# A change to a kernel

A Trainium2 kernel in raw Bass. Each change is traced through the code before it is run; then its result is given, and at the end why.

## The inputs

From the reference program:

~~~python
kernel_name = 'mk_gnn_resnorm_d2_gnn_r8_f12e94'
~~~

The reference program's inputs, by name, type and shape:

~~~text
x: float32 [12500, 256]
src: int32 [200000]
dst: int32 [200000]
L0_gnn_W1: float32 [256, 256]
L0_gnn_att_src1: float32 [1, 4, 64]
L0_gnn_att_dst1: float32 [1, 4, 64]
L0_gnn_b1: float32 [256]
L0_gnn_W2: float32 [256, 256]
L0_gnn_att_src2: float32 [1, 4, 64]
L0_gnn_att_dst2: float32 [1, 4, 64]
L0_gnn_b2: float32 [256]
L1_gnn_W_lin: float32 [256, 256]
L1_gnn_b_lin: float32 [256]
L1_gnn_W_gat: float32 [256, 256]
L1_gnn_attn_l: float32 [8, 32]
L1_gnn_attn_r: float32 [8, 32]
L1_gnn_gat_bias: float32 [256]
~~~

## The kernel

This version passes the check below. Parts that the changes do not touch are left out, as marked.

~~~python
import itertools
import concourse.bass as bass
from concourse import mybir
from contextlib import ExitStack
F32 = mybir.dt.float32
BF16 = mybir.dt.bfloat16
I32 = mybir.dt.int32
ALU = mybir.AluOpType
ACT = mybir.ActivationFunctionType
AX = mybir.AxisListType
ENG = mybir.EngineType
P = 128
N_NODES = 12500
N_EDGES = 200000
D = 256
G = 16
TILES = -(-N_EDGES // (P * G)) * G
WINDOWS = TILES // G
BLOCKS = -(-N_NODES // P)
PLACES = BLOCKS + 1
NODES_PAD = BLOCKS * P
REAL_TILES = -(-N_EDGES // P)
EDGES_PAD = TILES * P
SG = -(-TILES // P)
LAST_TILES = REAL_TILES - (WINDOWS - 1) * G
ROWS = SG * P
LONG = (WINDOWS - 1) * G + ROWS
WINDOW_ENDS = 6
BEGIN_AT = TILES
NATURAL_AT = BEGIN_AT + 8
OFF_W = NATURAL_AT + PLACES + 5
EXTRAS = 3
SLOTS = G + EXTRAS
ACC_W = D + 8
ADS_W = 24
MASKS = 4
BUFS, TURNS = 3, 2
UNROLL = BUFS * TURNS
CHUNK, INPUTS = 7, 3
REGIONS = 4
SPREAD = REGIONS - 1
BANK = 512
AT_LAST, AT_CODE, AT_SRC, COL_W = SLOTS, SLOTS + G, SLOTS + 2 * G, SLOTS + 3 * G
KINDS = 3
FOLD_PART, BIAS2_PART, BIAS1_PART = D, 2 * D + 2 * 8, 3 * D + 2 * 8
PARTS_W = BIAS1_PART + D + 2 * 4
BACK, PASS_W = 2 * G, KINDS * G
REGION_ROW, AD_ROW, WINDOW_ROW = 0, 32, 64
W_FLAG, W_AD, W_TILE, W_OWN, W_BACK, W_FLAG2, WIN = 4, 5, 8, 11, 12, 14, 16
FAR = 32768.0
PASSES_AT, TABLES_AT, TURN_AT, FOLD_AT, BIAS_AT, LATER_AT = 42, 60, 76, 84, 90, 4
BIG = 1e30
SLOPE = 0.2
OUT_SLOPE = 0.01
EPS = 1e-5
def build_program(nc, t):
    top = ExitStack()
    def sbuf(stack, name, shape, dtype):
        return stack.enter_context(nc.sbuf_tensor(name, shape, dtype))
    def psum(stack, name, shape, dtype=F32):
        return stack.enter_context(nc.psum_tensor(name, shape, dtype))
    def sem(name):
        return top.enter_context(nc.semaphore(name))
    table = [nc.dram_tensor(f"table{L}", (NODES_PAD, D + H), F32).ap() for L, H in enumerate((4, 4, 8))]
    turned_dram = nc.dram_tensor("turned", (BLOCKS, P, D), F32).ap()
    rel_dram = nc.dram_tensor("rel_rows", (ROWS // G, SLOTS * P), BF16).ap()
    mask_dram = nc.dram_tensor("mask_rows", (ROWS, MASKS * P), BF16).ap()
    col_dram = nc.dram_tensor("edge_cols", (P, WINDOWS * COL_W), F32).ap()
    pass_dram = nc.dram_tensor("pass_rows", (ROWS // G, PASS_W), BF16).ap()
    win_dram = nc.dram_tensor("window_rows", (WINDOWS, WIN), I32).ap()
    folded_dram = [nc.dram_tensor(f"folded{L}", (P, 2 * (D + 2 * H)), F32).ap() for L, H in ((1, 4), (2, 8))]
    parts_dram = nc.dram_tensor("bias_parts", (2 * 32 + 1, PARTS_W), BF16).ap()
    acc = sbuf(top, "acc", [P, (PLACES + SPREAD) * ACC_W], F32)
    ident = sbuf(top, "ident", [P, P], F32)
    iota_d = sbuf(top, "iota_d", [P, P], F32)
    off_row = sbuf(top, "off_row", [WINDOW_ROW + 1, OFF_W], I32)
# ... lines 77 to 83 left out
    def link_on(engine, s, start=0):
        n = [start]
        def link(ins):
            n[0] += 1
            ins.then_inc(s, 1)
            engine.wait_ge(s, n[0])
        link.n = n
        return link
    def words(engine, row, start, n, most):
        return nc.values_load_multi_w_load_instructions(
            off_row[row:row + 1, bass.ds(start, n)], engines=[engine.engine], min_val=0, max_val=most,
            skip_runtime_bounds_check_because="the tables clamp the block and the tile")[1]
# ... lines 96 to 100 left out
    N_TABLES = (6 + P // G) * 16
    def tile_tables(ph):
        o = 0
        def scratch(n):
            nonlocal o
            o += n
            assert o <= (PLACES + SPREAD) * ACC_W
            return acc[:, o - n:o]
# ... lines 109 to 149 left out
        B_TILE, B_WINDOW, B_WORD, B_BLOCK, B_NODE, B_WRAP, B_WRAP_PREV, B_WRAP_NEXT = range(8)
# ... lines 151 to 158 left out
        def begin_of(engine):
            tile, = words(engine, WINDOW_ROW, BEGIN_AT, 1, (WINDOWS - 1) * G)
            window, = words(engine, WINDOW_ROW, BEGIN_AT + 1, 1, WINDOWS - 1)
            return tile, window
        def start_choice(sp):
            sp.dma_start(window_blocks[:], t["window_first"].to_broadcast([P, WINDOWS])).then_inc(s_turn_at, 16)
        def start(sp):
            sp.wait_ge(s_turn_at, 17)
            tile, window = begin_of(sp)
            sp.dma_start(win_in, t["window_ends"][bass.ds(window, P), :]).then_inc(s_ends, 16)
            sp.dma_start(ends.rearrange("p (k t) -> p k t", k=2),
                         t["tile_ends"][:, :, bass.ds(tile, TILES)].to_broadcast([P, 2, TILES])).then_inc(s_ends, 16)
            sp.dma_start(edges, t["edge_rows"][bass.ds(tile, ROWS), :].rearrange("(j p) e -> p j e", p=P)).then_inc(s_rows, 16)
            for into_c, c in ((dst_c, 0), (next_c, 1), (src_c, 2)):
                sp.dma_start(into_c, t["edge_cols"][:, c, bass.ds(tile, TILES)]).then_inc(s_cols, 16)
        def on_pool(pool):
            nc.gpsimd.memset(ident[:], 0.0).then_inc(s_const, 1)
            pool.wait_ge(s_const, 1)
            nc.gpsimd.affine_select(out=ident[:], in_=ident[:], compare_op=ALU.not_equal, fill=1.0, base=0,
                                    pattern=[[-1, P]], channel_multiplier=1)
            nc.gpsimd.iota(iota_d[:], [[1, P]], 0, 0, allow_small_or_imprecise_dtypes=True)
# ... lines 180 to 371 left out
        def extra_columns(pe):
            pe.wait_ge(s_relx, 1)
            for e in range(EXTRAS):
                ins = nc.tensor.transpose(ps_c[:, e * P:(e + 1) * P], relx[:, e, :], ident[:])
            ins.then_inc(s_turnx, 1)
        def turned_passes(pe):
            pe.wait_ge(s_rowsout, 1)
            nc.tensor.transpose(ps_p[0:2 * SG, 0:P], passes[:], ident[:]).then_inc(s_turnp, 1)
        return start_choice, start, on_pool, on_dve, extra_columns, turned_passes, (ps_c, ps_p)
    as3 = as32[:].rearrange("p (b h) -> p b h", h=4)
    parts4 = ad_parts[:].rearrange("p (b h k) -> p b h k", h=8, k=3)
    HEADS = (4, 4, 8)
    CARRIED = (True, True, False)
    NODE_STAGES = ("w", "prep", "fold", "prep_pe", "prep_act", "chain", "merged", "v1", "v2", "value", "stats", "mean", "root",
                   "rinv", "shift", "node", "turned", "xT", "mm", "row", "att", "part", "scales")
    DEPTH = {"node": 8, "looprow": 3, "resrow": 8, "row": 3, "turned": 3}
    s = {n: sem("n_" + n) for n in NODE_STAGES}
    s_node, s_loop, s_res, s_row, s_out, s_rst = (
        [sem(f"n_dma_{n}{k}") for k in range(DEPTH[n.split("_")[0]])]
# ... lines 391 to 395 left out
    def clear_semaphores():
        with nc.Block() as block:
            @block.gpsimd
            def _(pool):
                for group in (per_layer, [*s.values(), *s_node, *s_loop, *s_res, *s_row, *s_out, *s_rst]):
                    first, last = group[0].num, group[-1].num
                    assert [x.num for x in group] == list(range(first, last + 1))
                    pool.sem_clear(range(first, last + 1))
    def first_columns(q, layer):
        for w in range(BUFS):
            q.dma_start(loaded[w][:], col_dram[:, w * COL_W:(w + 1) * COL_W]).then_inc(s_idx[layer][w], 16)
    def split_terms(link, rest, parts):
        for k in range(3):
            link(nc.vector.tensor_copy(parts[:, :, :, k], rest))
            if k < 2:
                link(nc.vector.tensor_tensor(rest, rest, parts[:, :, :, k], ALU.subtract))
    def input_phase():
        after, HA, tag = 0, HEADS[0], "n0_"
        WA, WL = D + 2 * HEADS[0], D + 2 * HEADS[2]
        chunks = BLOCKS // CHUNK
        with ExitStack() as ph, nc.Block() as block:
# ... lines 417 to 439 left out
            N_CONST, N_LATER = 16 * 2, 16 * 9
            def moved(engine, sems, c):
                engine.wait_ge(sems[c % INPUTS], 16 * (c // INPUTS + 1))
            @block.sync
            def _(sp):
                def load_later():
                    sp.wait_ge(s["prep_pe"], 1)
                    with nc.allow_non_contiguous_dma(reason="a bias in columns, once"):
                        for L in (1, 2):
                            sp.dma_start(later[L - 1][:, :, 0:D], t[f"w{L}"].rearrange("(k p) n -> p k n", p=P)).then_inc(s_later, 16)
                            sp.dma_start(later_att[L - 1][:], t[f"att{L}"].rearrange("(o k) n -> o k n", o=1).to_broadcast([P, 2, D])
                                         ).then_inc(s_later, 16)
                        sp.dma_start(wlin, t["w_lin"].rearrange("(k p) n -> p k n", p=P)).then_inc(s_later, 16)
                        sp.dma_start(blin_col[:], t["b_lin"].rearrange("o (k p) -> p (o k)", p=P)).then_inc(s_later, 16)
                        sp.dma_start(bias_row[:, 0:D], t["b_lin"]).then_inc(s_later, 16)
                        sp.dma_start(bias_row[:, BIAS2_PART:BIAS2_PART + D], t["bias2"]).then_inc(s_later, 16)
                        sp.dma_start(bias_row[:, BIAS1_PART:BIAS1_PART + D], t["bias1"]).then_inc(s_later, 16)
                def load_chunk(c):
                    if c >= INPUTS:
                        sp.wait_ge(s["mm"], (c - INPUTS + 1) * CHUNK)
                    sp.dma_start(inputs[c % INPUTS][:], t["x_turned"][c]).then_inc(s_node[c % INPUTS], 16)
                def store_chunk(c):
                    sp.wait_ge(s["row"], (c + 1) * CHUNK)
                    sp.dma_start(table[after][c * CHUNK * P:(c + 1) * CHUNK * P, :].rearrange("(j p) n -> p j n", p=P),
                                 rows_out[c % INPUTS][:, :, 0:D + HA]).then_inc(s_row[c % INPUTS], 16)
# ... lines 465 to 504 left out
            def _(pool):
                tables_on_pool(pool)
            @block.vector
            def _(dve):
                link = link_on(dve, s["chain"])
                def fold(w, att, H):
                    for k in range(2):
                        link(nc.vector.tensor_tensor(prod, w[:, :, 0:D], att[:, k, :].unsqueeze(1).to_broadcast([P, 2, D]),
                                                     ALU.mult))
                        link(nc.vector.tensor_reduce(w[:, :, D + k * H:D + (k + 1) * H],
                                                     prod.rearrange("p k (h c) -> p k h c", c=D // H), AX.X, ALU.add))
# ... lines 516 to 548 left out
                split_terms(link, rest, parts4[:, :, 0:HA, :])
            @block.tensor
            def _(pe):
                pe.wait_ge(s["prep_pe"], 1)
                for b in range(BLOCKS):
# ... lines 554 to 558 left out
                    for k in range(2):
                        at = (k * CHUNK + j) * P
                        last = nc.tensor.matmul(pm[b % 5][:, 0:WA], inputs[c % INPUTS][:, at:at + P], wmat[:, k, :],
                                                start=k == 0, stop=k == 1)
                    last.then_inc(s["mm"], 1)
# ... lines 564 to 568 left out
                    if b == TURN_AT:
                        pe.wait_ge(s_later, N_LATER)
                        pe.wait_ge(s_colsout, 1)
                        for jc in range(2):
                            for kc in range(2):
                                last = nc.tensor.transpose(pw[jc][:, kc * P:(kc + 1) * P], wlin[:, kc, jc * P:(jc + 1) * P],
                                                           ident[:])
                            last.then_inc(s["fold"], 1)
                    if b == FOLD_AT:
                        pe.wait_ge(s["prep_pe"], 2)
                        for kc in range(2):
                            for jc in range(2):
                                last = nc.tensor.matmul(pw[kc][:, 0:WL], wlinT[:, jc, kc * P:(kc + 1) * P],
                                                        later[1][:, jc, :], start=jc == 0, stop=jc == 1)
                        last.then_inc(s["fold"], 1)
                    if b == BIAS_AT:
                        pe.wait_ge(s["prep_pe"], 3)
                        for jc in range(2):
                            last = nc.tensor.matmul(pw[0][0:1, 0:WL], blin_col[:, jc:jc + 1], later[1][:, jc, :],
                                                    start=jc == 0, stop=jc == 1)
                        last.then_inc(s["fold"], 1)
    STAGES = ("compact", "srcT", "onehotT", "onehot", "scan", "seg", "rowsum", "rowin", "carry", "colsum",
# ... lines 591 to 601 left out
    def edge_phase(L):
        H = HEADS[L]
        C = D // H
        HG = H * G
        MW = D + 2 * H if CARRIED[L] else D + H
        TW = D + H
        W0 = L * WINDOWS
        CARRY = TOPS = CARRIED[L]
        HA = HEADS[L + 1] if CARRY else None
        WA = D + 2 * HA if CARRY else None
        NORMED = L == 1
        N_LOAD = 16 * 3
        LINEAR = L == 2
        COLS_AT, MAT_AT = 256, 264
        s_gat = [sem(f"e{L}_gathered{k}") for k in range(BUFS)]
        tag = f"e{L}_"
        with ExitStack() as ph, nc.Block() as block:
# ... lines 619 to 676 left out
            far_nodes = p_pair[:, 2 * P:3 * P]
            p_small = psum(ph, tag + "p_small", [P, 512])
            p_node = psum(ph, tag + "p_node", [P, 512])
            TURNED_AT = (0, P + 3 * HG)
            flat = lambda a: a[:].rearrange("o h g -> o (h g)")
            def used(u, i, size, n=0):
                return i * (UNROLL // size) + (u - n) // size + 1
            def group_of(u, i, n):
                return i * TURNS + (u - n + 2) // BUFS
            def pair_of(u, i, n):
                return i * BUFS + (u - n + 1) // TURNS
            def finished(w, n):
                return not isinstance(w, int) or 1 <= w - n <= BLOCKS
            def place_of(engine, w, n):
                return w - n if isinstance(w, int) else engine.snap(w - n)
            def in_group(w, n):
                return min(BUFS, BLOCKS + 1 - (w - n)) if isinstance(w, int) else BUFS
            def walk(engine, body, unrolled=2):
                def at(w, u, i, first=False):
                    regs = {}
                    def ago(n):
                        if n not in regs:
                            count = w + (W0 + 1 - n)
                            regs[n] = count if isinstance(w, int) else engine.snap(count)
                        return regs[n]
                    if isinstance(w, int):
                        body(w, u, i, ago, first)
                    else:
                        body(w if engine is nc.gpsimd else engine.snap(w), u, i, ago, first)
# ... lines 706 to 712 left out
            def tiles_of(w):
                return LAST_TILES if isinstance(w, int) and w == WINDOWS - 1 else G
            def gathered(w, turns):
                return turns * (16 * G) - 16 * (G - tiles_of(w))
            def wait(engine, s, n):
                if not (isinstance(n, int) and n <= 0):
                    engine.wait_ge(s, n)
            def wait_apart(engine, s, n):
                if not (isinstance(n, int) and n <= 0):
                    engine.wait_ge(s, n)
                    engine.sem_inc(s_apart, 1)
            def count(engine, n):
                return n if isinstance(n, int) else engine.snap(n)
            def far_count(engine, w):
                return 0 if isinstance(w, int) and w == 0 else (w * (3 * PLACES) - PLACES if isinstance(w, int)
                                                                else engine.snap(w * (3 * PLACES) - PLACES))
            @block.gpsimd
            def _(pool):
                def body(w, u, i, ago, first):
                    k, turns = u % BUFS, used(u, i, BUFS)
                    pool.wait_ge(s_idx[L][k], count(pool, turns * 16))
                    wait_apart(pool, st["extras"], ago(BUFS))
                    for g in range(tiles_of(w)):
                        if g % 4 == 0:
                            wait_apart(pool, s_mm[g // 4], ago(BUFS))
                        pool.indirect_dma_start(rows[k][:, g, 0:TW], None, table[L],
                                                bass.IndirectOffsetOnAxis(ap=idx[k][:, g:g + 1], axis=0)
                                                ).then_inc(s_gat[k], 16)
                walk(pool, body)
# ... lines 742 to 744 left out
                def last_blocks(w, u, i):
                    r = u % TURNS
                    if finished(w, 6):
                        if finished(w, 7):
                            wait_apart(sp, s["mm"], place_of(sp, w, 7))
                        sp.dma_start(turned[:].rearrange("p k e -> p (k e)"),
                                     turned_dram[bass.ds(place_of(sp, w, 7), 1)].rearrange("o p e -> (o p) e")).then_inc(s_rst[r], 16)
                def store_block(w, u):
                    r = u % TURNS
                    if finished(w, 8):
                        natural, = words(sp, WINDOW_ROW, w + (NATURAL_AT - 8) if isinstance(w, int) else sp.snap(w + (NATURAL_AT - 8)), 1,
                                         NODES_PAD - P)
                        wait_apart(sp, s["node"], place_of(sp, w, 8))
                        sp.dma_start(t["out"][bass.ds(natural, P), :], summed[r][:]).then_inc(s_out[r], 16)
# ... lines 759 to 793 left out
                def body(w, u, i, ago, first):
                    k, two = u % BUFS, u % TURNS
                    if not (isinstance(w, int) and w < BUFS):
                        wait_apart(sp, st["cols"], ago(BUFS))
                        sp.dma_start(loaded[k][:], col_dram[:, bass.ds(w * COL_W, COL_W)]).then_inc(s_idx[L][k], 16)
                    if CARRY:
                        carried(w, u, i)
                    else:
                        last_blocks(w, u, i)
                    wait_apart(sp, st["lookup"], ago(TURNS))
                    sp.dma_start(onehotT[two][:], rel_dram[bass.ds(w, 1), :].to_broadcast([P, SLOTS * P])).then_inc(s_ld[two], 16)
                    wait_apart(sp, st["fdist"], ago(TURNS))
                    sp.dma_start(mask[two][0:HG, :, :].rearrange("p m e -> p (m e)"),
                                 mask_dram[bass.ds(w * G, G), :].unsqueeze(0).to_broadcast([H, G, MASKS * P])
                                 ).then_inc(s_ld[two], 16)
                    sp.dma_start(passes[two][:], pass_dram[bass.ds(w, 1), :].rearrange("o (d g) -> o d g", d=KINDS)
                                 .unsqueeze(2).to_broadcast([1, KINDS, H, G])).then_inc(s_ld[two], 16)
                    if LINEAR:
                        store_block(w, u)
# ... lines 813 to 829 left out
            def _(act):
# ... lines 831 to 833 left out
                def later_places(off):
                    wide = acc[:, bass.ds(off + ACC_W, SPREAD * ACC_W)] if not isinstance(off, int) else acc[:, off + ACC_W:off + (1 + SPREAD) * ACC_W]
                    return wide.rearrange("p (r k) -> p r k", k=ACC_W)[:, :, 0:MW]
                def spread(off, done):
                    act.wait_ge(s_mm[3], done)
                    nc.scalar.copy(later_places(off), banks[:, 1:REGIONS, 0:MW]).then_inc(st["spread"], 1)
                def prepare_sums(off, done):
                    act.wait_ge(s_ones, done)
                    nc.scalar.copy(banks[:, 0, 0:MW], zero_col.to_broadcast([P, MW]))
                    nc.scalar.copy(banks[:, 1:REGIONS, 0:MW], later_places(off)).then_inc(st["cleared"], 1)
                def lookup_rows(two, turns, done):
                    act.wait_ge(s_ld[two], count(act, turns * N_LOAD))
                    nc.scalar.activation(onehotT[two][:], onehotT[two][:], ACT.Square, bias=minus_pidx[:, 0:1]
                                         ).then_inc(st["square"], 1)
                    act.wait_ge(st["square"], done)
                    nc.scalar.activation(onehotT[two][:], onehotT[two][:], ACT.Relu, bias=one_col[:, 0:1], scale=-1.0
                                         ).then_inc(st["onehotT"], 1)
                def merge_exponentials():
                    act.wait_ge(s["merged"], 1)
                    nc.scalar.activation(halves[:], halves[:], ACT.Exp).then_inc(s["merged"], 1)
                def exponentials(n, group):
                    act.wait_ge(s["prep"], count(act, group))
                    pair = scales[:, :, 0:n, :]
                    nc.scalar.activation(pair, pair, ACT.Exp).then_inc(s["prep_act"], 1)
                def roots(j, r):
                    act.wait_ge(s["mean"], j)
                    nc.scalar.activation(root[:, r:r + 1], mv[:, r, 1:2], ACT.Ln, bias=eps_col[:, 0:1]).then_inc(s["root"], 1)
                    act.wait_ge(s["root"], j)
                    nc.scalar.activation(rinv[:, r:r + 1], root[:, r:r + 1], ACT.Exp, scale=-0.5).then_inc(s["rinv"], 1)
                def normalise(j, r):
                    act.wait_ge(s["shift"], j)
                    nc.scalar.activation(own_row[r][:], own_row[r][:], ACT.Identity, bias=shift[:, r:r + 1], scale=rinv[:, r:r + 1]
                                         ).then_inc(s["node"], 1)
                def table_row(w, u, i):
                    r, third = (u - 7) % TURNS, (u - 8) % BUFS
                    if finished(w, 9):
                        act.wait_ge(s_row[r], count(act, pair_of(u, i, 9) * 16))
                    if third == 0 and finished(w, 10):
                        act.wait_ge(s["att"], count(act, group_of(u, i, 10)))
                    act.wait_ge(s["mm"], place_of(act, w, 7))
                    nc.scalar.copy(scores[:, third, :], p_node[:, D:WA])
                    nc.scalar.copy(rows_out[r][:], p_node[:, 0:WA]).then_inc(s["row"], 1)
                def take_turned(w, u):
                    r = (u - 6) % TURNS
                    act.wait_ge(s["turned"], place_of(act, w, 6))
                    for c in range(2):
                        half, out = p_one[:, TURNED_AT[c]:TURNED_AT[c] + P], turned_x[r][:, c * P:(c + 1) * P]
                        if NORMED:
                            last = nc.scalar.copy(out, half)
                        else:
                            last = nc.scalar.activation(out, half, ACT.Relu, bias=bias_col[:, c:c + 1])
                    last.then_inc(s["xT"], 1)
                def above_zero(w, u, i):
                    act.wait_ge(s["mm"], place_of(act, w, 5))
                    if finished(w, 6):
                        act.wait_ge(s["value"], place_of(act, w, 6))
                    nc.scalar.activation(part, p_node[:, 0:D], ACT.Relu, scale=1.0 - OUT_SLOPE).then_inc(s["part"], 1)
                def inverse_roots(j, r):
                    act.wait_ge(s["mean"], j)
                    nc.scalar.activation(root[:, r:r + 1], mv[:, r, 1:2], ACT.Ln, bias=eps_col[:, 0:1]).then_inc(s["root"], 1)
                    act.wait_ge(s["root"], j)
                    nc.scalar.activation(rinv[:, r:r + 1], root[:, r:r + 1], ACT.Exp, scale=-0.5).then_inc(s["rinv"], 1)
                def last_rows(w, u, i):
                    r = (u - 6) % TURNS
                    act.wait_ge(s["shift"], place_of(act, w, 6))
                    nc.scalar.activation(summed[r][:], summed[r][:], ACT.Identity, bias=shift[:, r:r + 1], scale=rinv[:, r:r + 1]
                                         ).then_inc(s["node"], 1)
                def carried(w, u, i):
                    if u % BUFS == 0 and finished(w, 5):
                        exponentials(in_group(w, 5), group_of(u, i, 5))
                    if NORMED and finished(w, 6):
                        normalise(place_of(act, w, 6), (u - 6) % TURNS)
                    if finished(w, 7):
                        table_row(w, u, i)
                def body(w, u, i, ago, first):
                    k, turns = u % BUFS, used(u, i, BUFS)
                    now, past = ago(0), ago(1)
                    if first:
                        lookup_rows(u % TURNS, used(u, i, TURNS), now)
                    wait(act, st["topread" if TOPS else "y2"], past)
                    nc.scalar.copy(p_look, zero_col.to_broadcast([P, 3 * HG]))
                    act.wait_ge(s_gat[k], count(act, gathered(w, turns)))
                    wait(act, st["srcT"], past)
                    nc.scalar.copy(srcc[:], rows[k][:, :, D:D + H].rearrange("p g h -> p h g")).then_inc(st["compact"], 1)
                    wait(act, st["settled"], ago(BUFS))
                    nc.scalar.copy(col[k][:], loaded[k][:, 0:AT_SRC]).then_inc(st["cols"], 1)
                    if not first:
                        older, old = words(act, WINDOW_ROW, w * WIN + W_BACK, 2, (PLACES - 1) * ACC_W)
                        if not (isinstance(w, int) and w == 1):
                            spread(older, ago(2))
                    if LINEAR and finished(w, 6):
                        inverse_roots(place_of(act, w, 6), (u - 6) % TURNS)
                    if NORMED and finished(w, 6):
                        roots(place_of(act, w, 6), (u - 6) % TURNS)
                    if not first:
                        prepare_sums(old, past)
                    if LINEAR and finished(w, 5):
                        above_zero(w, u, i)
                    if not (isinstance(w, int) and w == WINDOWS - 1):
                        lookup_rows((u + 1) % TURNS, used(u, i, TURNS, -1), count(act, now + 1))
                    if CARRY:
                        carried(w, u, i)
                    elif finished(w, 6):
                        last_rows(w, u, i)
                    act.wait_ge(st["gap"], now)
                    nc.scalar.activation(rows[k][:, :, D:D + H], gap[:], ACT.Exp).then_inc(st["erow"], 1)
                    wait(act, st["msg3"], past)
                    nc.scalar.activation(p_e, gap[:], ACT.Exp).then_inc(st["expo"], 1)
                    act.wait_ge(st["fmat"], now)
                    wait(act, st["rescaled"], past)
                    nc.scalar.activation(factor[:], p_small[:, MAT_AT:MAT_AT + H], ACT.Exp).then_inc(st["factor"], 1)
                    if CARRY and finished(w, 6):
                        take_turned(w, u)
                if CARRY:
                    act.wait_ge(s["w"], 16 * (2 if NORMED else 3))
                walk(act, body)
                older, = words(act, WINDOW_ROW, (WINDOWS - 1) * WIN + W_BACK + 1, 1, (PLACES - 1) * ACC_W)
                old, = words(act, WINDOW_ROW, (WINDOWS - 1) * WIN, 1, (PLACES - 1) * ACC_W)
                spread(older, W0 + WINDOWS - 1)
                prepare_sums(old, W0 + WINDOWS)
                for w in range(WINDOWS, BLOCKS + 8 if CARRY else BLOCKS + 7):
                    u, i = w % UNROLL, w // UNROLL
                    if w == WINDOWS + 3:
                        spread(old, W0 + WINDOWS)
                    if w == WINDOWS + 4:
                        merge_exponentials()
                    if LINEAR:
                        inverse_roots(w - 6, (u - 6) % TURNS)
                        if finished(w, 5):
                            above_zero(w, u, i)
                        last_rows(w, u, i)
                        continue
                    if NORMED and finished(w, 6):
                        roots(w - 6, (u - 6) % TURNS)
                    carried(w, u, i)
                    if finished(w, 6):
                        take_turned(w, u)
            @block.tensor
            def _(pe):
                def extras(k, slots, done):
                    pe.wait_ge(st["msg3"], done)
                    flat_rows = rows[k][:].rearrange("p g m -> p (g m)")
                    for e, slot in enumerate(slots):
                        r = (1 + e) * BANK
                        last = nc.tensor.matmul(p_mm[:, r:r + MW], onehot[:, G + e, :], flat_rows[:, bass.ds(slot * MW, MW)],
                                                start=False, stop=True, skip_group_check=True)
                    last.then_inc(st["extras"], 1)
                def product(g, k, region, done):
                    if g % 4 == 0:
                        pe.wait_ge(st[f"msg{g // 4}"], done)
                    ins = nc.tensor.matmul(p_mm[:, bass.ds(region, MW)], onehot[:, g, :], rows[k][:, g, :], start=False,
                                           stop=True, skip_group_check=True)
                    if g % 4 == 3:
                        ins.then_inc(s_mm[g // 4], 1)
                    return ins
                def lookup(k, slot, column, ad):
                    return nc.tensor.matmul(p_look[:, column], onehotT[k][:, slot * P:(slot + 1) * P],
                                            ad_parts[:, bass.ds(ad, 3 * H)], start=False, stop=True, skip_group_check=True)
                def far_blocks(older, younger, flag, count0, done):
                    per = (older is not None) + 2 * (younger is not None)
                    with pe.If(flag != 0):
                        if older is not None:
                            wait_apart(pe, st["erow"], done)
                        with pe.Fori(0, PLACES) as b:
                            n = pe.snap(b * per + count0)
                            if older is not None:
                                n = pe.snap(n + 1)
                                wait_apart(pe, s_turn, n)
                                for g in range(G):
                                    ins = nc.tensor.matmul(p_mm[:, 0:MW], onehot[:, g, :], rows[older][:, g, :],
                                                           start=g == 0, stop=g == G - 1)
                                ins.then_inc(s_done, 1)
                            if younger is not None:
                                n = pe.snap(n + 1)
                                wait_apart(pe, s_turn, n)
                                for g in range(G):
                                    ins = nc.tensor.transpose(p_mm[:, g * P:(g + 1) * P], onehot[:, g, :], ident[:])
                                ins.then_inc(s_done, 1)
                                n = pe.snap(n + 1)
                                wait_apart(pe, s_turn, n)
                                ad = pe.snap(b * ADS_W)
                                for g in range(G):
                                    ins = lookup(younger, g, slice(g * 3 * H, (g + 1) * 3 * H), ad)
                                ins.then_inc(s_done, 1)
                    with pe.Else():
                        pe.sem_inc(s_done, per * PLACES)
                def last_sums(w, u, i):
                    r = (u - 5) % TURNS
                    wait_apart(pe, s["v1"], place_of(pe, w, 5))
                    if finished(w, 6):
                        wait_apart(pe, s["value"], place_of(pe, w, 6))
                    nc.tensor.matmul(p_node[:, 0:D], one_parts, bias2_parts, start=True, stop=False)
                    nc.tensor.matmul(p_node[:, 0:D], ident[:], vin[:], start=False, stop=True)
                    pe.wait_ge(s_rst[r], count(pe, pair_of(u, i, 5) * 16))
                    nc.tensor.matmul(p_node[:, D:2 * D], one_parts, lin_parts, start=True, stop=False)
                    for c in range(2):
                        nc.tensor.matmul(p_node[:, D:2 * D], turned[:, c, :], lin[:, c, :], start=False, stop=False)
                    nc.tensor.matmul(p_node[:, D:2 * D], slope_ident, vin[:], start=False, stop=True).then_inc(s["mm"], 1)
                def multiply(w, u):
                    r = (u - 6) % TURNS
                    wait_apart(pe, s["xT"], place_of(pe, w, 6))
                    if finished(w, 7):
                        wait_apart(pe, s["row"], place_of(pe, w, 7))
                    for c in range(2):
                        nc.tensor.matmul(p_node[:, 0:WA], turned_x[r][:, c * P:(c + 1) * P], wmat[:, c, :], start=c == 0, stop=False)
                    nc.tensor.matmul(p_node[:, 0:WA], sum_parts[:], bias_parts[:], start=False, stop=True).then_inc(s["mm"], 1)
                def turn(w, u):
                    r = (u - 6) % TURNS
                    wait_apart(pe, s["node" if NORMED else "value"], place_of(pe, w, 6))
                    for c in range(2):
                        last = nc.tensor.transpose(p_one[:, TURNED_AT[c]:TURNED_AT[c] + P], own_row[r][:, c * P:(c + 1) * P], ident[:])
                    last.then_inc(s["turned"], 1)
                if LINEAR:
                    pe.wait_ge(s_lin, 49)
                def body(w, u, i, ago, first):
                    k, two = u % BUFS, u % TURNS
                    now, past = ago(0), ago(1)
                    def round_words():
                        regions = None if first else words(pe, REGION_ROW, (w - 1) * G, G, (REGIONS - 1) * BANK)
                        offs = words(pe, AD_ROW, w * G, G, (PLACES - 1) * ADS_W)
                        flag, *extra_ad = words(pe, WINDOW_ROW, w * WIN + W_FLAG, 1 + EXTRAS, (PLACES - 1) * ADS_W)
                        slots = words(pe, WINDOW_ROW, w * WIN + W_TILE, EXTRAS, G - 1)
                        return regions, offs, flag, extra_ad, slots
                    behind_jump = u == 0 and not isinstance(w, int)
                    if not behind_jump:
                        regions, offs, flag, extra_ad, slots = round_words()
                    def products(q):
                        if not first:
                            for g in range(4 * q, 4 * q + 4):
                                product(g, (k - 1) % BUFS, regions[g], past)
                    wait_apart(pe, st["compact"], now)
                    wait_apart(pe, st["topread" if TOPS else "y2"], past)
                    nc.tensor.transpose(p_src[0:HG, 0:P], srcc[:].rearrange("p h g -> p (h g)"), ident[:]
                                        ).then_inc(st["srcT"], 1)
                    if LINEAR and finished(w, 5):
                        last_sums(w, u, i)
                    if behind_jump:
                        regions, offs, flag, extra_ad, slots = round_words()
                    wait_apart(pe, st["scan"], now)
                    wait_apart(pe, st["factor"], past)
                    for dst, col, o in ((0, fwd[:, P - 1:P], 0), (1, bwd[:, 0:1], P)):
                        last = nc.tensor.transpose(p_small[0:1, o:o + HG], col, ident[0:HG, 0:HG])
                    last.then_inc(st["rowsum"], 1)
                    pe.wait_ge(st["onehotT"], now)
                    for g in range(G):
                        lookup(two, g, slice(g * 3 * H, (g + 1) * 3 * H), offs[g])
                    far_blocks(None if first else (k - 1) % BUFS, two, flag, far_count(pe, w), past)
                    for e in range(EXTRAS):
                        last = lookup(two, G + e, bass.ds(slots[e] * (3 * H), 3 * H), extra_ad[e])
                    last.then_inc(st["lookup"], 1)
                    if not first:
                        wait_apart(pe, st["cleared"], past)
                    products(0)
                    wait_apart(pe, st["carry"], now)
                    for o, src in ((COLS_AT, outf), (COLS_AT + 1, outb)):
                        last = nc.tensor.transpose(p_small[0:HG, o:o + 1], flat(src), ident[0:1, 0:1])
                    last.then_inc(st["colsum"], 1)
                    products(1)
                    wait_apart(pe, st["top"], now)
                    nc.tensor.transpose(p_top[:, 0:HG], seg[:], ident[0:HG, 0:HG]).then_inc(st["topT"], 1)
                    products(2)
                    if not first:
                        extras((k - 1) % BUFS, words(pe, WINDOW_ROW, (w - 1) * WIN + W_TILE, EXTRAS, G - 1), past)
                    products(3)
                    wait_apart(pe, st["fdist"], now)
                    nc.tensor.matmul(p_small[:, MAT_AT:MAT_AT + H], first_row[:], fdiff[:], start=True, stop=True
                                     ).then_inc(st["fmat"], 1)
                    if CARRY and finished(w, 6):
                        wait_apart(pe, st["topread"], now)
                        turn(w, u)
                        multiply(w, u)
                if CARRY:
                    pe.wait_ge(s["w"], 16 * (2 if NORMED else 3))
                    pe.wait_ge(s["prep_pe"], 1)
                walk(pe, body)
                if LINEAR:
                    last_sums(WINDOWS, WINDOWS % UNROLL, WINDOWS // UNROLL)
                if CARRY:
                    pe.wait_ge(st["topread"], W0 + WINDOWS)
                    turn(WINDOWS, WINDOWS % UNROLL)
                regions = words(pe, REGION_ROW, (WINDOWS - 1) * G, G, (REGIONS - 1) * BANK)
                old_slots = words(pe, WINDOW_ROW, (WINDOWS - 1) * WIN + W_TILE, EXTRAS, G - 1)
                flag, = words(pe, WINDOW_ROW, (WINDOWS - 1) * WIN + W_OWN, 1, 1)
                far_blocks((WINDOWS - 1) % BUFS, None, flag, far_count(pe, WINDOWS), W0 + WINDOWS)
                wait_apart(pe, st["cleared"], W0 + WINDOWS)
                for g in range(LAST_TILES):
                    last = product(g, (WINDOWS - 1) % BUFS, regions[g], W0 + WINDOWS)
                extras((WINDOWS - 1) % BUFS, old_slots, W0 + WINDOWS)
                pe.wait_ge(st["extras"], W0 + WINDOWS)
                pe.sem_inc(s_mm[3], 1)
                for q in range(LAST_TILES // 4, 3):
                    pe.sem_inc(s_mm[q], 1)
                if CARRY:
                    multiply(WINDOWS, WINDOWS % UNROLL)
                for w in range(WINDOWS + 1, BLOCKS + 7) if CARRY else ():
                    turn(w, w % UNROLL)
                    multiply(w, w % UNROLL)
                if LINEAR:
                    pe.wait_ge(s["chain"], 2)
                    for half in range(2):
                        last = nc.tensor.matmul(p_one[:, half * H:(half + 1) * H], chain_row[:], chain_top[:, half, :], start=True, stop=True)
                    last.then_inc(s["turned"], 1)
                    for w in range(WINDOWS + 1, BLOCKS + 6):
                        last_sums(w, w % UNROLL, w // UNROLL)
            @block.vector
            def _(dve):
                def add_first(off, done):
                    dve.wait_ge(s_mm[3], done)
                    dve.wait_ge(st["rescaled"], done)
                    sums = acc[:, bass.ds(off, MW)]
                    nc.vector.tensor_tensor(sums, sums, p_mm[:, 0:MW], ALU.add).then_inc(st["added"], 1)
                def rescale(off, done):
                    dve.wait_ge(st["factor"], done)
                    before = done - 1 if isinstance(done, int) else count(dve, done - 1)
                    wait(dve, st["added"], before)
                    wait(dve, st["spread"], before)
                    num = acc[:, bass.ds(off, D)].rearrange("p (h c) -> p h c", h=H)
                    nc.vector.tensor_tensor(num, num, factor[:].unsqueeze(2).to_broadcast([P, H, C]), ALU.mult)
                    den = acc[:, bass.ds(off + D, H)]
                    nc.vector.tensor_tensor(den, den, factor[:], ALU.mult).then_inc(st["rescaled"], 1)
                def one_hot(slot, n, k, column, nodes):
                    return nc.vector.tensor_tensor(
                        onehot[:, slot:slot + n, :], col[k][:, column:column + n].unsqueeze(2).to_broadcast([P, n, P]),
                        nodes.unsqueeze(1).to_broadcast([P, n, P]), ALU.is_equal)
                def message(k, q, n=4):
                    gs = slice(4 * q, 4 * q + n)
                    feats = rows[k][:, gs, 0:D].rearrange("p g (h c) -> p g h c", h=H)
                    return nc.vector.tensor_tensor(feats, feats, p_e[:, gs, :].unsqueeze(3).to_broadcast([P, n, H, C]),
                                                   ALU.mult)
                def far_blocks(older, younger, flag, count0, steps0, done):
                    per = (older is not None) + 2 * (younger is not None)
                    if older is not None:
                        wait_apart(dve, st["expo"], done)
                    with dve.If(flag != 0):
                        nc.vector.tensor_copy(far_nodes, iota_d[:]).then_inc(s_step, 1)
                        if older is not None:
                            dve.wait_ge(st["rescaled"], done)
                            for q in range(4):
                                message(older, q)
                        with dve.Fori(0, PLACES) as b:
                            wait_apart(dve, s_step, dve.snap(b + (steps0 + 1)))
                            n = dve.snap(b * per + count0)
                            if older is not None:
                                for q in range(4):
                                    ins = one_hot(4 * q, 4, older, AT_CODE + 4 * q, far_nodes)
                                ins.then_inc(s_turn, 1)
                                n = dve.snap(n + 1)
                                wait_apart(dve, s_done, n)
                                sums = acc[:, bass.ds(b * ACC_W, MW)]
                                nc.vector.tensor_tensor(sums, sums, p_mm[:, 0:MW], ALU.add)
                            if younger is not None:
                                for q in range(4):
                                    ins = one_hot(4 * q, 4, younger[0], AT_CODE + 4 * q, far_nodes)
                                ins.then_inc(s_turn, 1)
                                n = dve.snap(n + 1)
                                wait_apart(dve, s_done, n)
                                nc.vector.tensor_copy(onehotT[younger[1]][:, 0:G * P], p_mm[:]).then_inc(s_turn, 1)
                                n = dve.snap(n + 1)
                                wait_apart(dve, s_done, n)
                            nc.vector.tensor_scalar(far_nodes, far_nodes, float(P), None, ALU.add).then_inc(s_step, 1)
                        if older is not None:
                            nc.vector.memset(p_e, 1.0).then_inc(s_ones, 1)
                    with dve.Else():
                        dve.sem_inc(s_turn, per * PLACES)
                        dve.sem_inc(s_step, 1 + PLACES)
                        if older is not None:
                            dve.sem_inc(s_ones, 1)
                def quarter(k, q, done, before, n=4):
                    wait(dve, s_mm[q], before)
                    ins = one_hot(4 * q, n + EXTRAS if q == 3 else n, k, 4 * q, p_iota)
                    if 4 * q + n in (G, LAST_TILES):
                        ins.then_inc(st["settled"], 1)
                    if q == 0:
                        dve.wait_ge(s_ones, done)
                    message(k, q, n).then_inc(st[f"msg{q}"], 1)
                LINKS = (4, 4, 5)
                VALUE_LINKS = 2 if NORMED else 1
                def steps(u, i):
                    turn, k = divmod(u, BUFS)
                    every, earlier = sum(LINKS) + BUFS * VALUE_LINKS, sum(LINKS[:k]) + k * VALUE_LINKS
                    n = [0]
                    base = i * (TURNS * every) + (turn * every + earlier)
                    def link(ins):
                        n[0] += 1
                        ins.then_inc(s["chain"], 1)
                        dve.wait_ge(s["chain"], count(dve, base + n[0]))
                    def skip(n_links):
                        n[0] += n_links
                        dve.sem_inc(s["chain"], n_links)
                    return link, skip
                def sums_of(first, n):
                    sums = acc[:, bass.ds(first * ACC_W, n * ACC_W)] if not isinstance(first, int) else acc[:, first * ACC_W:(first + n) * ACC_W]
                    sums = sums.rearrange("p (b k) -> p b k", k=ACC_W)
                    return sums[:, :, 0:D], sums[:, :, D:D + H], sums[:, :, D + H:MW]
                def some_of(a, first, n, wide):
                    flat_a = a[:].rearrange("p b h -> p (b h)")
                    return flat_a[:, bass.ds(first * wide, n * wide)].rearrange("p (b h) -> p b h", h=wide)
                def logits(link, first, n):
                    num, den, tops = sums_of(first, n)
                    share, own, high = scales[:, 0, 0:n, :], scales[:, 1, 0:n, :], most[:, 0:n, :]
                    target, loop = some_of(adst_all, first, n, H), some_of(own_all, first, n, H)
                    link(nc.vector.tensor_scalar(high, den, 0.0, -BIG, ALU.is_equal, ALU.mult))
                    link(nc.vector.tensor_tensor(share, high, tops, ALU.add))
                    link(nc.vector.tensor_tensor(share, share, target, ALU.add))
                    link(nc.vector.scalar_tensor_tensor(share, share, SLOPE, share, ALU.mult, ALU.max))
                    link(nc.vector.tensor_tensor(high, share, loop, ALU.max))
                    nc.vector.tensor_tensor(share, share, high, ALU.subtract)
                    nc.vector.tensor_tensor(own, loop, high, ALU.subtract).then_inc(s["prep"], 1)
                def shares(link, first, n, group):
                    num, den, tops = sums_of(first, n)
                    share, own, high = scales[:, 0, 0:n, :], scales[:, 1, 0:n, :], most[:, 0:n, :]
                    dve.wait_ge(s["prep_act"], group)
                    link(nc.vector.tensor_tensor(high, den, share, ALU.mult))
                    link(nc.vector.scalar_tensor_tensor(high, own, 1e-16, high, ALU.max, ALU.add))
                    link(nc.vector.reciprocal(high, high))
                    nc.vector.tensor_tensor(own, own, high, ALU.mult)
                    link(nc.vector.tensor_tensor(share, share, high, ALU.mult))
# ... lines 1251 to 1268 left out
                def shifts(w, u):
                    j, r = place_of(dve, w, 6), (u - 6) % TURNS
                    dve.wait_ge(s["rinv"], j)
                    nc.vector.scalar_tensor_tensor(shift[:, r:r + 1], mv[:, r, 0:1], -1.0, rinv[:, r:r + 1], ALU.mult, ALU.mult
                                                   ).then_inc(s["shift"], 1)
                def attention(link, first, n, rows_done):
                    dve.wait_ge(s["row"], rows_done)
                    some = lambda a, wide: a[:, bass.ds(first * wide, n * wide)]
                    parts = some(ad_parts[:], ADS_W).rearrange("p (b h k) -> p b h k", h=8, k=3)[:, :, 0:HA, :]
                    out, left = scores[:, 0:n, HA:2 * HA], rest[:, 0:n, :]
                    link(nc.vector.tensor_copy(parts[:, :, :, 0], out))
                    link(nc.vector.tensor_tensor(left, out, parts[:, :, :, 0], ALU.subtract))
                    link(nc.vector.tensor_copy(parts[:, :, :, 1], left))
                    link(nc.vector.tensor_tensor(left, left, parts[:, :, :, 1], ALU.subtract))
                    if not NORMED:
                        nc.vector.tensor_copy(some(as32[:], HA).rearrange("p (b h) -> p b h", h=HA), scores[:, 0:n, 0:HA])
                    nc.vector.tensor_copy(parts[:, :, :, 2], left).then_inc(s["att"], 1)
# ... lines 1286 to 1290 left out
                    def link(ins):
                        n[0] += 1
                        ins.then_inc(s["scales"], 1)
                        dve.wait_ge(s["scales"], n[0])
# ... lines 1295 to 1341 left out
                def last_blocks(w, u, i):
# ... lines 1343 to 1345 left out
                    if finished(w, 5):
# ... lines 1347 to 1349 left out
                        dve.wait_ge(s["part"], j)
                        nc.vector.tensor_tensor(summed[r][:], p_node[:, D:2 * D], part, ALU.add).then_inc(s["value"], 1)
                    if group:
                        if isinstance(w, int) and w - 4 > BLOCKS - BUFS:
# ... lines 1354 to 1374 left out
                def last_shift(w, u):
                    r = (u - 6) % TURNS
                    dve.wait_ge(s["rinv"], place_of(dve, w, 6))
                    nc.vector.scalar_tensor_tensor(shift[:, r:r + 1], mv[:, r, 0:1], -1.0, rinv[:, r:r + 1], ALU.mult, ALU.mult
                                                   ).then_inc(s["shift"], 1)
                def body(w, u, i, ago, first):
# ... lines 1381 to 1385 left out
                    def quarters(q):
                        if not first:
                            quarter((k - 1) % BUFS, q, past, ago(2))
# ... lines 1389 to 1410 left out
                    dve.wait_ge(st["rowsum"], now)
                    rf = p_small[0:1, 0:HG].rearrange("o (h g) -> o h g", g=G)
                    rb = p_small[0:1, P:P + HG].rearrange("o (h g) -> o h g", g=G)
                    if first:
                        nc.vector.memset(inf[:, :, 0:1], -BIG)
# ... lines 1416 to 1433 left out
                    dve.wait_ge(st["colsum"], now)
                    nc.vector.scalar_tensor_tensor(seg[:], m[0:HG, 2, :], p_small[0:HG, COLS_AT:COLS_AT + 1], seg[:], ALU.add, ALU.max
                                                   ).then_inc(st["top1"], 1)
                    dve.wait_ge(st["tail_sum"], now)
                    nc.vector.tensor_tensor(nxt[:], nxt[:], tail[:], ALU.max).then_inc(st["tail"], 1)
                    dve.wait_ge(st["top1"], now)
                    nc.vector.scalar_tensor_tensor(seg[:], m[0:HG, 3, :], p_small[0:HG, COLS_AT + 1:COLS_AT + 2], seg[:], ALU.add, ALU.max
                                                   ).then_inc(st["top"], 1)
                    quarters(3)
# ... lines 1443 to 1490 left out
                if LINEAR:
# ... lines 1492 to 1496 left out
                    dve.wait_ge(s_lin, 48)
                    nc.vector.tensor_scalar(slope_ident, ident[:], OUT_SLOPE, None, ALU.mult)
                    for c in range(2):
                        diagonal = lin[:, c, c * P:(c + 1) * P]
                        last = nc.vector.tensor_tensor(diagonal, diagonal, ident[:], ALU.add)
                    last.then_inc(s_lin, 1)
                walk(dve, body)
# ... lines 1504 to 1542 left out
def kernel(x, src, dst, L0_gnn_W1, L0_gnn_att_src1, L0_gnn_att_dst1, L0_gnn_b1, L0_gnn_W2, L0_gnn_att_src2,
# ... lines 1544 to 1548 left out
    def flat_row(a):
        return np.ascontiguousarray(np.asarray(a).reshape(1, -1))
# ... lines 1551 to 1565 left out
    def columns(a):
        return a.reshape(REAL_TILES, P).T[:, tile_of(long)]
# ... lines 1568 to 1585 left out
    t = {n: nc.dram_tensor(f"in_{n}", a.shape, mybir.dt.from_np(a.dtype), kind="ExternalInput").ap()
         for n, a in arrays.items()}
    t["out"] = nc.dram_tensor("result", (NODES_PAD, D), F32, kind="ExternalOutput").ap()
# ... lines 1589 to 1592 left out
~~~

## The check

Each version is built for the chip and then run in the instruction-level simulator with its race detector on. The run must end, and the outputs must be finite and agree with the reference within bounds. A version can fail by a data race, a semaphore race, a deadlock, NaN or inf, wrong values, a read of memory that it has not written, or a refusal by the build. The simulator fills memory that was never written with NaN and refuses most reads of bytes that still belong to an earlier tile.

## Change 1, to the kernel above

~~~diff
--- before.py
+++ after.py
@@ -1048,6 +1048,7 @@
                 def body(w, u, i, ago, first):
                     k, two = u % BUFS, u % TURNS
                     now, past = ago(0), ago(1)
+                    IDLE_TURNS, IDLE_AT = 8, 3 * P
                     def round_words():
                         regions = None if first else words(pe, REGION_ROW, (w - 1) * G, G, (REGIONS - 1) * BANK)
                         offs = words(pe, AD_ROW, w * G, G, (PLACES - 1) * ADS_W)
@@ -1102,6 +1103,8 @@
                         wait_apart(pe, st["topread"], now)
                         turn(w, u)
                         multiply(w, u)
+                    for _ in range(IDLE_TURNS):
+                        nc.tensor.transpose(p_small[:, IDLE_AT:IDLE_AT + P], ident[:], ident[:])
                 if CARRY:
                     pe.wait_ge(s["w"], 16 * (2 if NORMED else 3))
                     pe.wait_ge(s["prep_pe"], 1)
~~~

### Trace

1. Hunk by hunk.
   - Hunk 1 adds two Python constants to the TensorE body of `edge_phase`: `IDLE_TURNS = 8` and `IDLE_AT = 3 * P = 384`.
   - Hunk 2 adds, at the end of every round of that body, eight `nc.tensor.transpose(p_small[:, 384:512], ident[:], ident[:])`. They touch `p_small` (one PSUM tensor) and `ident`. They carry no wait and no increment.

2. Shape and legality. `p_small = psum(ph, tag + "p_small", [P, 512])` is F32, so 512 × 4 = 2048 bytes per partition, exactly one bank. Columns 384 to 511 lie inside it. Both operands are the F32 128×128 `ident` in SBUF, already used as a transpose identity by this engine, for instance in `nc.tensor.transpose(p_src[0:HG, 0:P], ..., ident[:])`. The output is F32 in PSUM. No operand is illegal and no space is added.

3. Does an idle transpose overwrite live bytes? The printed columns of `p_small` are:
   - `o:o + HG` for o = 0 and 128. HG is 64 or 128, so this reaches at most column 255.
   - 256 and 257 for the column sums.
   - 264 to 264 + H, at most 271, for the matmul under `st["fmat"]`.

   Columns 384 to 511 meet none of these, so the bytes are disjoint.

4. Do the accumulate bits matter? A transpose may clear the bits of the whole bank. The `fmat` matmul is a single one with `start=True, stop=True`, and the others are transposes. No group stays open in `p_small` across the idle transposes, so no sum is lost.

5. Who else uses this bank when the transposes run? TensorE's last earlier write there is `matmul(p_small[:, MAT_AT:MAT_AT + H], first_row[:], fdiff[:], ...).then_inc(st["fmat"], 1)`. ScalarE then does `act.wait_ge(st["fmat"], now)`, waits for `rescaled` of the past round, and reads with `nc.scalar.activation(factor[:], p_small[:, MAT_AT:MAT_AT + H], ACT.Exp).then_inc(st["factor"], 1)`. That read covers all 128 partitions of the bank, hence every quadrant.

6. Which line makes TensorE wait for that read before the idle transposes? The wait for `st["factor"]` is `wait_apart(pe, st["factor"], past)` before the `rowsum` transposes, and it belongs to the next round. Within the round, everything after the `fmat` matmul sits under `if CARRY and finished(w, 6):`.

7. Round w = 0 of layer 0, where `W0 = 0`, `now = 1`, `past = 0`. `finished(0, 6)` tests 1 <= -6 and is false, so `turn` and `multiply` are skipped. TensorE issues `fmat` and then eight 128-column writes into the same bank. ScalarE is released by `fmat` reaching 1, and `wait(act, st["rescaled"], 0)` emits nothing. The ScalarE read and the eight TensorE writes are both free to run from that point, with no edge either way.

8. A middle round with CARRY, w = 10. `finished` holds, so `multiply` does `wait_apart(pe, s["xT"], place_of(pe, w, 6))`, the value 4. The fourth `xT` comes from `take_turned(w, u)` in the same round, which ScalarE issues after `factor` on its strict FIFO queue. The idle transposes therefore follow that read, and these rounds close. The gap remains where `finished(w, 6)` is false, as in round 0.

9. Layer 2 (`LINEAR`): CARRY is false, so nothing stands between `fmat` and the idle transposes in any round, including a middle one and the last at w = WINDOWS - 1. The read of `factor` is unordered against them every time.

10. Does disjointness of columns excuse it? The Trainium skill's PSUM page says that two engines on one bank and quadrant collide even at disjoint columns, that the hardware does not arbitrate, and that ordering has to be by bank and quadrant. The kernel's existing wait fits this: `st["factor"]` is awaited before the `rowsum` transposes, though their columns 0 to 255 do not overlap 264 to 271.

11. VectorE's reads of the same bank. The `rowsum` and `colsum` results are consumed before `st["top"]`, and TensorE passes `wait_apart(pe, st["top"], now)` before `topT`. The printed column-sum reads are thus behind TensorE when the idle transposes start. The row reads precede `carry`, whose producing lines are partly left out. No further finding is drawn here.

12. Could the additions deadlock or disturb a count? They wait on nothing and increment nothing, so every semaphore value keeps its meaning.

13. Weighing. The additions fit and leave all live bytes alone, but in round 0 and in every round of layer 2 TensorE writes the `p_small` bank while ScalarE's `factor` read is ordered only after `fmat`. That is an unordered PSUM bank conflict, present from the first round. The forecast is a failure as a data race; values computed without collision modelling would stay right, so no other fault competes.

Verdict before the run: it fails with a data race (chance of passing: 9 in 100).

### Result

The version failed with a data race.

~~~text
PsumBankConflict: PSUM bank conflict (core 0): Activation READ(e0_p_small) and the earlier PE WRITE(e0_p_small) both use PSUM bank 6, partitions 0-31, and nothing orders them: the earlier instruction is PE instruction #244 and engine Activation is only synchronized with PE instructions through #236.
Prior Instruction I-4500 :  PE Matmult out=[dt.float32@e0_p_small_set+384:[[512, 128], [1, 128]]] in=[dt.float32@ident_set:[[128, 128], [1, 128]], dt.float32@ident_set:[[128, 128], [1, 128]]] start_tensor_calc=True stop_tensor_calc=True is_transpose=True tile_size=(128, 128) tile_position=(0, 0) 
Current Instruction I-3182 : ACT Activation wait:S[e_fmat]>=1 out=[dt.float32@e0_factor_set:[[4, 128], [1, 4]]] in=[dt.float32@e0_p_small_set+264:[[512, 128], [1, 4]], 0, 1, 0] func=ActivationFunctionType.Exp  update:S[e_factor]++1
~~~

## Trying a fix

Step 7 found this: ScalarE's `factor` read at `e0_p_small` +264, released by `e_fmat` >= 1, meets the write at +384 in bank 6. PE #244 is eight past #236, matching the eight idle transposes. TensorE needs `st["factor"]` at `now` first, which also closes step 9.

~~~diff
--- before.py
+++ after.py
@@ -1104,4 +1104,5 @@
                         turn(w, u)
                         multiply(w, u)
+                    pe.wait_ge(st["factor"], now)
                     for _ in range(IDLE_TURNS):
                         nc.tensor.transpose(p_small[:, IDLE_AT:IDLE_AT + P], ident[:], ident[:])
~~~

The wait puts all eight writes behind the `factor` read in every round and layer. In all but the last round TensorE next waits for `compact`, which ScalarE raises only after that read, so no cycle is added there. No count changes. The remaining risk is the last round, or a VectorE read of `p_small` in left-out lines; `top` is already awaited, and the same body makes a deadlock there unlikely. Chance of passing: 91 in 100.

The patched version passed the check.

The run confirms that the wait orders the eight writes after the `factor` read and that no deadlock follows, the last round included; it was not run on a chip. The patch cures the fault and keeps all eight transposes at their place. From `w` = 7 of a carried layer, the `xT` wait already gave this order. Elsewhere the patch gives up the overlap of the transposes with ScalarE's read.

## Why change 1 failed

The deciding rule, on the Trainium skill's PSUM page, is that two engines need an order per bank and quadrant, and `p_small` is a single bank. Before the change, TensorE's next write there came behind `wait_apart(pe, st["factor"], past)`. A chip is exposed too (not run): the PSUM page measures TensorE writes overlapping ScalarE reads as `PSUM_COLLISION`, with mostly wrong data read.

The trace in hindsight. The forecast was right. Step 7 decided it with round 0, and step 10 supplied the bank rule, which the message confirms by objecting to disjoint columns. Recounted and holding: the 2048 bytes of step 2, the columns of step 3, and the `xT` value of 4 in step 8. Step 11 rested partly on left-out lines and drew no finding. The failing run stopped in layer 0, so it did not reach step 9's conflict in layer 2. The patched version keeps the eight writes and puts the wait for `st["factor"]` at `now` before them, in layer 2 as well.

To carry over. When TensorE writes are added to a PSUM tensor, find what orders them against every other engine's reads and writes in the same bank and quadrants, both those before and those after them, in the first round as well as a middle one; unused columns of the bank give no protection.
